# A change to a kernel

A Trainium2 kernel in Tile for eight cores. Each change is traced through the code before it is run; then its result is given, and at the end why.

## The inputs

From the reference program:

~~~python
kernel_name = 'mk_seq_postln_d1_jaxref_r8_a51fd0'
~~~

The reference program's inputs, by name, type and shape, before any split over the cores:

~~~text
L0_attn_x: bfloat16 [4, 1024, 128]
L0_attn_w_aq: bfloat16 [128, 8, 128]
L0_attn_w_ak: bfloat16 [128, 8, 128]
L0_attn_w_av: bfloat16 [128, 8, 128]
L0_attn_w_ao: bfloat16 [8, 128, 128]
L0_ffn_w1_w: bfloat16 [512, 128]
L0_ffn_w1_s: bfloat16 [512]
L0_ffn_w2_w: bfloat16 [512, 128]
L0_ffn_w2_s: bfloat16 [512]
L0_ffn_h1_w: bfloat16 [512, 512]
L0_ffn_h1_s: bfloat16 [512]
L0_ffn_h2_w: bfloat16 [512, 512]
L0_ffn_h2_s: bfloat16 [512]
L0_ffn_w3_w: bfloat16 [128, 512]
L0_ffn_w3_s: bfloat16 [128]
~~~

## The kernel

This version passes the check below.

~~~python
import numpy as np
import ml_dtypes
from contextlib import ExitStack
import concourse.bass as bass
from concourse import mybir
from concourse.libnrt import (
    PhysicalAddress,
    get_dma_mask_from_physical,
    logical_to_physical_core_id,
)
F32 = mybir.dt.float32
BF16 = mybir.dt.bfloat16
ACT = mybir.ActivationFunctionType
ALU = mybir.AluOpType
ENG = mybir.EngineType
NH = 4
T = 1024
EPS = 1e-5
ALL = ("core_a", "core_b", "hbm")
CHUNKS = {"W": (0, 4), "U": (4, 2), "V": (6, 2)}
def input_shard_spec():
    spec = {
        "L0_attn_x": (("core_a", "core_b"), None, None),
        "L0_attn_w_aq": (None, "hbm", None),
        "L0_attn_w_ak": (None, "hbm", None),
        "L0_attn_w_av": (None, "hbm", None),
        "L0_attn_w_ao": ("hbm", None, None),
    }
    for n in ("w1", "w2", "h1", "h2", "w3"):
        spec[f"L0_ffn_{n}_w"] = (ALL, None)
        spec[f"L0_ffn_{n}_s"] = (ALL,)
    return spec
def _tables():
    pos = np.arange(T, dtype=np.float64)
    freq = np.power(10000.0, -np.arange(64, dtype=np.float64) / 64)
    ang = freq[:, None] * pos[None, :]
    cos = np.cos(ang)
    sin = np.sin(ang)
    tab = np.zeros((128, 2, 2, 512), np.float64)
    for half in range(2):
        for row in (0, 64):
            tab[row : row + 64, half, 0] = cos[:, half * 512 : half * 512 + 512]
            tab[row : row + 64, half, 1] = sin[:, half * 512 : half * 512 + 512]
    pair = np.zeros((128, 2, 128))
    for r in range(8):
        for a in range(16):
            pair[r * 16 + a, 0, (r // 2) * 16 + a] = 1
            pair[r * 16 + a, 1, 64 + (r // 2) * 16 + a] = 1
    small = np.concatenate([np.eye(128), pair.reshape(128, 256)], axis=1)
    bf = ml_dtypes.bfloat16
    return np.ascontiguousarray(tab.reshape(128, 2048)).astype(bf), small.astype(bf)
def _score_tiles(q0, nq):
    tiles = []
    cur, width = [], 0
    off = [(J, max(0, J + 1 - q0)) for J in range(q0 + nq - 1)]
    for J, i0 in sorted(off, key=lambda p: p[1]):
        w = (nq - i0) * 128
        for t in tiles:
            if t[1] + w <= 512:
                t[0].append((J, i0, nq - i0, t[1]))
                t[1] += w
                break
        else:
            tiles.append([[(J, i0, nq - i0, 0)], w])
    diag = [(q0 + i, i, 1, i * 128) for i in range(nq)]
    if nq * 128 + tiles[-1][1] <= 512:
        short = tiles.pop()
        tiles.append([diag + [(J, i0, n, c + nq * 128) for J, i0, n, c in short[0]], nq * 128 + short[1]])
    else:
        tiles.append([diag, nq * 128])
    return tiles[-1:] + tiles[:-1]
def kernel(tc, ins, outs):
    nc = tc.nc
    out = outs[0]
    x = ins["L0_attn_x"]
    tab_np, small_np = _tables()
    tab_d = nc.inline_tensor(tab_np, name="rope_tab")
    small_d = nc.inline_tensor(small_np, name="small_tab")
    V, G = nc.vector, nc.gpsimd
    es = ExitStack()
    with es:
        const = es.enter_context(tc.tile_pool(name="const", bufs=1))
        work = es.enter_context(tc.tile_pool(name="work", bufs=2))
        dram = es.enter_context(tc.tile_pool(name="dram", bufs=1, space=bass.MemoryType.DRAM))
        ps_s = es.enter_context(tc.tile_pool(name="ps_s", bufs=2, space=bass.MemoryType.PSUM))
        ps_r = es.enter_context(tc.tile_pool(name="ps_r", bufs=4, space=bass.MemoryType.PSUM))
        rx, snd, fin, gat = {}, {}, {}, {}
        for c, (q0, nq) in CHUNKS.items():
            rx[c] = const.tile([128, nq, 128], BF16, name=f"rx{c}")
            snd[c] = const.tile([128, nq, 128], BF16, name=f"snd{c}")
            fin[c] = const.tile([128, nq // 2, 128], BF16, name=f"fin{c}")
            gat[c] = dram.tile([4, nq * 128, 128], BF16, name=f"gat{c}")
        wmine = const.tile([128, 704], BF16, name="wmine")
        wall = const.tile([128, 8, 704], BF16, name="wall")
        cc = es.enter_context(
            tc.collective(
                replica_groups=[list(range(8))],
                shared_outs=[*(t[:] for t in rx.values()), *(t[:] for t in gat.values()), wall[:]],
                sems=7,
            )
        )
        sem_rx = dict(zip("WUV", cc.sems[0:3]))
        sem_gat = dict(zip("WUV", cc.sems[3:6]))
        sem_w = cc.sems[6]
        small = const.tile([128, 384], BF16, name="small")
        tab = const.tile([128, 2, 2, 512], BF16, name="tab")
        xn = const.tile([128, 8, 128], BF16, name="xn")
        wq = const.tile([128, 512], BF16, name="wq")
        wk = const.tile([128, 512], BF16, name="wk")
        wv = const.tile([128, 512], BF16, name="wv")
        wo = const.tile([128, 4, 128], BF16, name="wo")
        w12 = const.tile([128, 128], BF16, name="w12")
        h12 = const.tile([128, 512], BF16, name="h12")
        w3n = const.tile([16, 512], BF16, name="w3n")
        s12 = const.tile([128, 1], BF16, name="s12")
        sh12 = const.tile([128, 1], BF16, name="sh12")
        s3 = const.tile([16, 1], BF16, name="s3")
        ident = small[:, 0:128]
        xr = x[0].rearrange("(k p) m -> p k m", p=128)
        col = lambda n: ins[f"L0_ffn_{n}_s"][:].rearrange("(p o) -> p o", o=1)
        nc.sync.dma_start(out=xn[:, 0:4], in_=xr[:, 0:4])
        nc.scalar.dma_start(out=small[:, 0:128], in_=small_d[:, 0:128])
        nc.scalar.dma_start(out=wk[:], in_=ins["L0_attn_w_ak"][:].rearrange("m h d -> m (h d)"))
        nc.sync.dma_start(out=wq[:], in_=ins["L0_attn_w_aq"][:].rearrange("m h d -> m (h d)"))
        nc.sync.dma_start(out=tab[:, 0], in_=tab_d[:, 0:1024])
        nc.sync.dma_start(out=wv[:], in_=ins["L0_attn_w_av"][:].rearrange("m h d -> m (h d)"))
        nc.sync.dma_start(out=wo[:], in_=ins["L0_attn_w_ao"][:].rearrange("h d m -> d h m"))
        nc.sync.dma_start(out=xn[:, 4:8], in_=xr[:, 4:8])
        nc.sync.dma_start(out=tab[:, 1], in_=tab_d[:, 1024:2048])
        nc.sync.dma_start(out=h12[0:64], in_=ins["L0_ffn_h1_w"][:])
        nc.sync.dma_start(out=h12[64:128], in_=ins["L0_ffn_h2_w"][:])
        nc.sync.dma_start(out=w12[0:64], in_=ins["L0_ffn_w1_w"][:])
        nc.sync.dma_start(out=w12[64:128], in_=ins["L0_ffn_w2_w"][:])
        nc.sync.dma_start(out=w3n[:], in_=ins["L0_ffn_w3_w"][:])
        nc.sync.dma_start(out=small[:, 128:384], in_=small_d[:, 128:384])
        warm = const.tile([128, 512], BF16, name="warm")
        V.memset(warm[:], 0.0)
        warm_f = const.tile([128, 1], F32, name="warm_f")
        nc.scalar.activation(out=warm_f[:], in_=warm[:, 0:1], func=ACT.Exp)
        mhalf = const.tile([128, 2, 1], F32, name="mhalf")
        G.memset(mhalf[:], -0.5)
        vp = const.tile([128, 8, 4, 130], BF16, name="vp")
        G.memset(vp[:, :, :, 128:130], 1.0)
        with nc.allow_non_contiguous_dma(reason="small scale vectors"):
            G.dma_start(out=s12[0:64], in_=col("w1"))
            G.dma_start(out=s12[64:128], in_=col("w2"))
            G.dma_start(out=sh12[0:64], in_=col("h1"))
            G.dma_start(out=sh12[64:128], in_=col("h2"))
            G.dma_start(out=s3[:], in_=col("w3"))
        def warmup(n):
            pt = ps_s.tile([128, 1024], F32, name="pwarm", tag="s")
            for _ in range(n):
                nc.tensor.matmul(pt[:, 0:512], lhsT=warm[:, 0:128], rhs=warm[:], start=True, stop=True)
        xT = const.tile([128, 1024], BF16, name="xT")
        rot = {
            kind: [const.tile([128, 2, 1024], BF16, name=f"{kind}r{p}") for p in range(2)] for kind in "qk"
        }
        wraw = {"q": wq, "k": wk}
        wvT = const.tile([128, 512], BF16, name="wvT")
        wvo = const.tile([128, 512], BF16, name="wvo")
        def evac(eng, out, in_):
            if eng is V:
                V.tensor_copy(out, in_)
            else:
                nc.scalar.copy(out=out, in_=in_)
        def xpose(hf, eng):
            pt = ps_r.tile([128, 512], BF16, name="pt", tag="r")
            for k in range(4):
                nc.tensor.transpose(pt[:, k * 128 : k * 128 + 128], xn[:, hf * 4 + k, :], ident)
            evac(eng, xT[:, hf * 512 : hf * 512 + 512], pt[:])
        def rope(kind, p, hf, eng=None, eng2=None):
            rhs = xT[:, hf * 512 : hf * 512 + 512]
            ab = work.tile([128, 2, 512], BF16, name="ab", bufs=3)
            t = work.tile([128, 2, 2, 512], BF16, name="ropet", bufs=3)
            def part(eo):
                def go():
                    pr = ps_r.tile([128, 512], F32, name="pr", tag="r")
                    for hh in range(2):
                        c = (2 * p + hh) * 128 + eo * 64
                        nc.tensor.matmul(
                            pr[hh * 64 : hh * 64 + 64, :], lhsT=wraw[kind][:, c : c + 64], rhs=rhs, start=True, stop=True
                        )
                    evac(eng if eo == 0 else eng2, ab[:, eo, :], pr[:])
                    V.tensor_tensor(
                        out=t[:, eo],
                        in0=ab[:, eo, :].rearrange("p (o n) -> p o n", o=1).to_broadcast([128, 2, 512]),
                        in1=tab[:, hf],
                        op=ALU.mult,
                    )
                    if eo == 1:
                        dst = rot[kind][p]
                        c = slice(hf * 512, hf * 512 + 512)
                        V.tensor_tensor(out=dst[:, 0, c], in0=t[:, 0, 0], in1=t[:, 1, 1], op=ALU.subtract)
                        G.tensor_tensor(out=dst[:, 1, c], in0=t[:, 1, 0], in1=t[:, 0, 1], op=ALU.add)
                return go
            return [part(0), part(1)]
        def vprep():
            pt = ps_r.tile([128, 512], BF16, name="pt", tag="r")
            for h in range(4):
                nc.tensor.transpose(pt[:, h * 128 : h * 128 + 128], wv[:, h * 128 : h * 128 + 128], ident)
            nc.scalar.copy(out=wvT[:], in_=pt[:])
        def vprep2():
            pw = ps_r.tile([128, 512], F32, name="pw", tag="r")
            for h in range(4):
                nc.tensor.matmul(
                    pw[:, h * 128 : h * 128 + 128], lhsT=wvT[:, h * 128 : h * 128 + 128], rhs=wo[:, h, :], start=True, stop=True
                )
            nc.scalar.copy(out=wvo[:], in_=pw[:])
        def vproj(k, eng=None):
            def go():
                pv_ = ps_r.tile([128, 512], F32, name="pvp", tag="r")
                nc.tensor.matmul(pv_[:], lhsT=xT[:, k * 128 : k * 128 + 128], rhs=wvo[:], start=True, stop=True)
                evac(eng, vp[:, k, :, 0:128], pv_[:].rearrange("p (h d) -> p h d", h=4))
            return go
        w12s = const.tile([128, 128], BF16, name="w12s")
        h12s = const.tile([128, 512], BF16, name="h12s")
        w3s = const.tile([16, 512], BF16, name="w3s")
        def wscale():
            V.tensor_scalar(out=w12s[:], in0=w12[:], scalar1=s12[:], scalar2=None, op0=ALU.mult)
            for dst, src, sc in ((h12s, h12, sh12), (w3s, w3n, s3)):
                V.tensor_scalar(
                    out=dst[:].rearrange("p (k R j) -> p k R j", k=4, R=8),
                    in0=src[:].rearrange("p (R k j) -> p k R j", k=4, R=8),
                    scalar1=sc[:],
                    scalar2=None,
                    op0=ALU.mult,
                )
        def wpose():
            pt = ps_r.tile([128, 704], BF16, name="ptw", tag="r")
            nc.tensor.transpose(pt[:, 0:128], w12s[:], ident)
            for k in range(4):
                nc.tensor.transpose(pt[:, 128 + k * 128 : 256 + k * 128], h12s[:, k * 128 : k * 128 + 128], ident)
            for k in range(4):
                nc.tensor.transpose(pt[:, 640 + k * 16 : 656 + k * 16], w3s[:, k * 128 : k * 128 + 128], small[0:16, 0:16])
            V.tensor_copy(wmine[:].rearrange("p (j n) -> p n j", j=16), pt[:].rearrange("p (n j) -> p n j", j=16))
            inc = cc.remote_dma_broadcast_einops(wall[:], wmine[:], remote_sem=sem_w, repeat="R p n -> S p R n")
            cc.wait_inc(sem_w, inc, acquire=[wall[:]])
        wallv = wall[:].rearrange("p R (j n) -> p n (R j)", j=16)
        def w_l1(which, c):
            return wallv[:, which * 4 + c, :]
        def w_h(which, k, c):
            return wallv[:, 8 + k * 8 + which * 4 + c, :]
        def w_o(k):
            return wallv[:, 40 + k, :]
        acc = {c: const.tile([128, nq, 128], F32, name=f"acc{c}") for c, (q0, nq) in CHUNKS.items()}
        def attn(c, p):
            q0, nq = CHUNKS[c]
            tiles = _score_tiles(q0, nq)
            P = work.tile([128, 4, 2, 512], BF16, name="P", bufs=2)
            qr, kr = rot["q"][p], rot["k"][p]
            where = {}
            spieces = []
            for n, (items, width) in enumerate(tiles):
                for J, i0, ni, o in items:
                    for i in range(ni):
                        where[J, i0 + i] = (n, o + i * 128)
                def score(n=n, items=items, width=width):
                    ps = ps_s.tile([128, 2, 512], F32, name="ps", tag="s")
                    for J, i0, ni, o in items:
                        for eo in range(2):
                            for hh in range(2):
                                rows = slice(hh * 64, hh * 64 + 64)
                                qc = (q0 + i0) * 128
                                nc.tensor.matmul(
                                    ps[:, hh, o : o + ni * 128],
                                    lhsT=kr[rows, eo, J * 128 : J * 128 + 128],
                                    rhs=qr[rows, eo, qc : qc + ni * 128],
                                    start=(eo == 0),
                                    stop=(eo == 1),
                                )
                    nc.scalar.activation(
                        out=P[:, n, :, 0:width], in_=ps[:, :, 0:width], func=ACT.Exp, scale=1.0 / 128
                    )
                    if n == 0:
                        dg = P[:, n, :, 0 : nq * 128].rearrange("p h (b i) -> p h b i", i=128)
                        G.affine_select(
                            out=dg,
                            in_=dg,
                            pattern=[[0, 2], [0, nq], [1, 128]],
                            compare_op=ALU.is_ge,
                            fill=0.0,
                            base=0,
                            channel_multiplier=-1,
                        )
                spieces.append(score)
            def pvpart(hh, i0):
                def go():
                    pv = ps_r.tile([128, 2, 256], F32, name="pv", tag="r")
                    h = 2 * p + hh
                    for s in range(2):
                        last = q0 + i0 + s
                        for J in range(last + 1):
                            n, o = where[J, i0 + s]
                            nc.tensor.matmul(
                                pv[:, s, 0:129],
                                lhsT=P[:, n, hh, o : o + 128],
                                rhs=vp[:, J, h, 0:129],
                                start=(J == 0),
                                stop=(J == last),
                            )
                    rinv = work.tile([128, 2, 1], F32, name="rinv")
                    V.reciprocal(rinv[:], pv[:, :, 128:129])
                    tmp = work.tile([128, 2, 128], F32, name="tmp", bufs=3)
                    V.tensor_tensor(
                        out=tmp[:], in0=pv[:, :, 0:128], in1=rinv[:].to_broadcast([128, 2, 128]), op=ALU.mult
                    )
                    ac = acc[c][:, i0 : i0 + 2, :]
                    if h == 0:
                        V.scalar_tensor_tensor(
                            out=ac, in0=xn[:, q0 + i0 : q0 + i0 + 2, :], scalar=0.5, in1=tmp[:], op0=ALU.mult, op1=ALU.add
                        )
                    elif h == 3:
                        V.tensor_tensor(out=snd[c][:, i0 : i0 + 2, :], in0=ac, in1=tmp[:], op=ALU.add)
                    else:
                        G.tensor_tensor(out=ac, in0=ac, in1=tmp[:], op=ALU.add)
                return go
            return spieces, [pvpart(hh, i0) for hh in range(2) for i0 in range(0, nq, 2)]
        def a2a(c):
            inc = cc.remote_dma_broadcast_einops(
                rx[c][:], snd[c][:], remote_sem=sem_rx[c], rearrange="R (S a) k m -> S (R a) k m"
            )
            cc.wait_inc(sem_rx[c], inc, acquire=[rx[c][:]])
        def layernorm(src, dst, nt):
            st = work.tile([128, 2, 6], F32, name="st")
            mv = work.tile([128, 2, 2], F32, name="mv")
            for t in range(nt):
                V.bn_stats(out=st[:, t, :], in_=src[:, t, :])
                V.bn_aggr(out=mv[:, t, :], in_=st[:, t, :])
            ve = work.tile([128, 2, 1], F32, name="ve")
            V.tensor_scalar(out=ve[:, 0:nt], in0=mv[:, 0:nt, 1:2], scalar1=EPS, scalar2=None, op0=ALU.add)
            rstd = work.tile([128, 2, 1], F32, name="rstd")
            G.tensor_tensor(out=rstd[:, 0:nt], in0=ve[:, 0:nt], in1=mhalf[:, 0:nt], op=ALU.pow)
            for t in range(nt):
                V.tensor_scalar(
                    out=dst[:, t, :], in0=src[:, t, :], scalar1=mv[:, t, 0:1], scalar2=rstd[:, t, :], op0=ALU.subtract, op1=ALU.mult
                )
        def ffn(c):
            q0, nq = CHUNKS[c]
            nt = nq // 2
            N = nt * 128
            S = {}
            def f_in():
                p1 = ps_r.tile([128, nt, 128], F32, name="p1", tag="r")
                rv = rx[c][:].rearrange("p (t o) m -> p t o m", o=2)
                for o in range(2):
                    nc.tensor.matmul(
                        p1[:], lhsT=small[:, 128 + o * 128 : 256 + o * 128], rhs=rv[:, :, o, :], start=(o == 0), stop=(o == 1)
                    )
                S["y"] = work.tile([128, nt, 128], BF16, name=f"y{c}")
                layernorm(p1, S["y"], nt)
            def f_t():
                pt = ps_r.tile([128, N], BF16, name="pt", tag="r")
                for t in range(nt):
                    nc.tensor.transpose(pt[:, t * 128 : t * 128 + 128], S["y"][:, t, :], ident)
                S["yT"] = work.tile([128, N], BF16, name=f"yT{c}")
                V.tensor_copy(S["yT"][:], pt[:])
                S["h"] = work.tile([128, 4, N], BF16, name=f"h0{c}")
            kk = 4 // nt
            parts = 2 if c == "V" else 1
            step = kk // parts
            def f_l1(k0):
                def go():
                    ab = ps_s.tile([128, 2, kk, N], F32, name="pab", tag="s")
                    for h in range(parts):
                        for which in range(2):
                            for k in range(h * step, h * step + step):
                                nc.tensor.matmul(
                                    ab[:, which, k, :], lhsT=w_l1(which, k0 + k), rhs=S["yT"][:], start=True, stop=True
                                )
                    for h in range(parts):
                        ks = slice(h * step, h * step + step)
                        th = work.tile([128, step, N], F32, name=f"th{step}")
                        nc.scalar.activation(out=th[:], in_=ab[:, 0, ks], func=ACT.Tanh, scale=0.5)
                        V.scalar_tensor_tensor(out=th[:], in0=th[:], scalar=1.0, in1=ab[:, 0, ks], op0=ALU.add, op1=ALU.mult)
                        V.scalar_tensor_tensor(
                            out=S["h"][:, k0 + h * step : k0 + h * step + step, :],
                            in0=th[:],
                            scalar=0.5,
                            in1=ab[:, 1, ks],
                            op0=ALU.mult,
                            op1=ALU.mult,
                        )
                return go
            def f_h(which):
                def go():
                    ph = ps_s.tile([128, 4, N], F32, name="ph", tag="s")
                    hn = work.tile([128, 4, N], BF16, name=f"h{which + 1}{c}")
                    w = 4 // parts
                    def first(o, k):
                        return k == 0 and (parts == 1 or o == 0)
                    def end(o, k):
                        return k == 3 and (parts == 1 or o == 3)
                    for kh in range(parts):
                        for o in range(4):
                            for k in range(kh * w, kh * w + w):
                                nc.tensor.matmul(
                                    ph[:, o, :], lhsT=w_h(which, k, o), rhs=S["h"][:, k, :], start=first(o, k), stop=end(o, k)
                                )
                    for oh in range(parts):
                        os_ = slice(oh * w, oh * w + w)
                        nc.scalar.activation(out=hn[:, os_], in_=ph[:, os_], func=ACT.Gelu)
                    S["h"] = hn
                return go
            def f_out():
                po = ps_r.tile([128, nt, 128], F32, name="po", tag="r")
                for t in range(nt):
                    for k in range(4):
                        nc.tensor.matmul(
                            po[:, t, :], lhsT=S["h"][:, k, t * 128 : t * 128 + 128], rhs=w_o(k), start=(k == 0), stop=(k == 3)
                        )
                z = work.tile([128, nt, 128], F32, name=f"z{c}")
                V.tensor_tensor(out=z[:], in0=po[:], in1=S["y"][:], op=ALU.add)
                layernorm(z, fin[c], nt)
                gather(c)
            return [f_in, f_t, *[f_l1(k0) for k0 in range(0, 4, kk)], f_h(0), f_h(1), f_out]
        def gather(c):
            q0, nq = CHUNKS[c]
            nt = nq // 2
            sem = sem_gat[c]
            for arm in tc.SwitchCoreId([ENG.Pool, ENG.SP]):
                r = arm.logical % 8
                dst_phys = logical_to_physical_core_id(arm.logical - r, arm.node_id_4, trn_type="TRN2")
                pa = PhysicalAddress.from_phys(dst_phys, node_id=arm.node_id_4)
                mask = get_dma_mask_from_physical(arm.pa.phys, dst_phys)
                dv = gat[c][:].rearrange("b (t o c a) m -> c o b a t m", t=nt, o=2, c=8, a=16)[r]
                cc.remote_dma(
                    dv, fin[c][:], remote_sem=sem, pid=pa.pnc, routing_id=pa.rid, dma_engine_mask=mask
                )
                if r == 0:
                    total = 0
                    for rr in range(8):
                        sp = logical_to_physical_core_id(arm.logical + rr, arm.node_id_4, trn_type="TRN2")
                        total += bin(get_dma_mask_from_physical(sp, dst_phys)).count("1")
                    cc.wait_inc(sem, total, acquire=[gat[c][:]])
                    ov = out[:, q0 * 128 : (q0 + nq) * 128, :].rearrange("b (s r) m -> s b (r m)", s=16)
                    iv = gat[c][:].rearrange("b (s r) m -> s b (r m)", s=16)
                    nc.sync.dma_start(out=ov, in_=iv)
        def mix(main, *fillers):
            fill = [f for fs in fillers for f in fs]
            n = len(main)
            done = 0
            for i, m in enumerate(main):
                m()
                want = (len(fill) * (i + 1)) // n
                while done < want:
                    fill[done]()
                    done += 1
        def run(*fs):
            for f in fs:
                f()
        warmup(6)
        xpose(0, None)
        ropes = {(k, p, hf): rope(k, p, hf, None, V if p else None) for hf in range(2) for p in range(2) for k in "kq"}
        (sw0, pw0), (sw1, pw1) = attn("W", 0), attn("W", 1)
        (su0, pu0), (su1, pu1) = attn("U", 0), attn("U", 1)
        (sv0, pv0), (sv1, pv1) = attn("V", 0), attn("V", 1)
        fw, fu, fv = ffn("W"), ffn("U"), ffn("V")
        vps = [vproj(k, (None, V)[k in (5, 7)]) for k in range(8)]
        R = ropes
        run(*R["k", 0, 0], *R["q", 0, 0])
        xpose(1, None)
        vprep()
        run(*R["k", 0, 1])
        vprep2()
        run(R["q", 0, 1][0], sw0[0], R["q", 0, 1][1], vps[0], sw0[1], vps[1], sw0[2], vps[2], vps[3])
        run(R["k", 1, 0][0], su0[0], pw0[0], R["k", 1, 0][1], vps[4], su0[1], pw0[1], R["q", 1, 0][0], su0[2])
        run(R["q", 1, 0][1], vps[5], pw0[2], pw0[3], sw1[0], pu0[0], R["k", 1, 1][0], sw1[1], pu0[1], R["k", 1, 1][1])
        run(sw1[2], sv0[0], vps[6], pw1[0], R["q", 1, 1][0], sv0[1], pw1[1], R["q", 1, 1][1], vps[7], pw1[2], sv0[2], pw1[3])
        a2a("W")
        run(sv0[3], pv0[0], su1[0], wscale, wpose, su1[1], pv0[1], su1[2])
        with tc.manual_schedule(engines={ENG.PE}):
            run(sv1[0], fw[0], pu1[0], sv1[1], pu1[1], sv1[2], fw[1])
            a2a("U")
            run(sv1[3], fw[2], pv1[0], fw[3])
            with tc.high_priority():
                run(pv1[1])
                a2a("V")
            run(fu[0], fw[4], fu[1], fu[2])
            with tc.high_priority():
                fv[0]()
            run(fw[5])
            with tc.high_priority():
                run(*fv[1:3])
            run(fu[3], fw[6])
            with tc.high_priority():
                run(fv[3])
            run(fu[4])
            with tc.high_priority():
                run(fv[4])
            run(fu[5])
            with tc.high_priority():
                run(fv[5])
~~~

## The check

Each version is built for the chip and then run in the instruction-level simulator with its race detector on. The run must end, and the outputs must be finite and agree with the reference within bounds. A version can fail by a data race, a semaphore race, a deadlock, NaN or inf, wrong values, a read of memory that it has not written, or a refusal by the build. The simulator fills memory that was never written with NaN and refuses most reads of bytes that still belong to an earlier tile. Tile gives a tile its slot at its first write; tiles of one tag take their slots in the order in which the code first writes them, while other ready work may be reordered; a deadlock over slots is found when the kernel is built. The race detector takes semaphore waits and drains, with what follows from them, as order. Queue order serves between TensorE's matmuls and transposes, except in the row-tile case below; on another engine it does not order a compute instruction's write after an earlier compute instruction's read, whatever the distance. It also counts as data races, when nothing orders them, two engines on one PSUM bank and 32-partition quadrant, reads included; two matmuls from different row tiles of one tiling mode into one bank and quadrant; and two Pool instructions in which different Q7 cores both read or both write the same 16 partitions, the cores being counted from each operand's start partition. A wait on an engine's compute instruction covers its earlier compute instructions. Most reads of SBUF or PSUM bytes last written under another tensor's name are refused, padding included.

## Change 1, to the kernel above

~~~diff
--- before.py
+++ after.py
@@ -88,20 +88,21 @@
         for c, (q0, nq) in CHUNKS.items():
             rx[c] = const.tile([128, nq, 128], BF16, name=f"rx{c}")
             snd[c] = const.tile([128, nq, 128], BF16, name=f"snd{c}")
-            fin[c] = const.tile([128, nq // 2, 128], BF16, name=f"fin{c}")
-            gat[c] = dram.tile([4, nq * 128, 128], BF16, name=f"gat{c}")
+        for g in range(2):
+            fin[g] = const.tile([128, 2, 128], BF16, name=f"fin{g}")
+            gat[g] = dram.tile([4, 512, 128], BF16, name=f"gat{g}")
         wmine = const.tile([128, 704], BF16, name="wmine")
         wall = const.tile([128, 8, 704], BF16, name="wall")
         cc = es.enter_context(
             tc.collective(
                 replica_groups=[list(range(8))],
                 shared_outs=[*(t[:] for t in rx.values()), *(t[:] for t in gat.values()), wall[:]],
-                sems=7,
+                sems=6,
             )
         )
         sem_rx = dict(zip("WUV", cc.sems[0:3]))
-        sem_gat = dict(zip("WUV", cc.sems[3:6]))
-        sem_w = cc.sems[6]
+        sem_gat = cc.sems[3:5]
+        sem_w = cc.sems[5]
         small = const.tile([128, 384], BF16, name="small")
         tab = const.tile([128, 2, 2, 512], BF16, name="tab")
         xn = const.tile([128, 8, 128], BF16, name="xn")
@@ -119,9 +120,9 @@
         xr = x[0].rearrange("(k p) m -> p k m", p=128)
         col = lambda n: ins[f"L0_ffn_{n}_s"][:].rearrange("(p o) -> p o", o=1)
         nc.sync.dma_start(out=xn[:, 0:4], in_=xr[:, 0:4])
-        nc.scalar.dma_start(out=small[:, 0:128], in_=small_d[:, 0:128])
         nc.scalar.dma_start(out=wk[:], in_=ins["L0_attn_w_ak"][:].rearrange("m h d -> m (h d)"))
-        nc.sync.dma_start(out=wq[:], in_=ins["L0_attn_w_aq"][:].rearrange("m h d -> m (h d)"))
+        nc.sync.dma_start(out=small[:, 0:128], in_=small_d[:, 0:128])
+        nc.scalar.dma_start(out=wq[:], in_=ins["L0_attn_w_aq"][:].rearrange("m h d -> m (h d)"))
         nc.sync.dma_start(out=tab[:, 0], in_=tab_d[:, 0:1024])
         nc.sync.dma_start(out=wv[:], in_=ins["L0_attn_w_av"][:].rearrange("m h d -> m (h d)"))
         nc.sync.dma_start(out=wo[:], in_=ins["L0_attn_w_ao"][:].rearrange("h d m -> d h m"))
@@ -155,7 +156,11 @@
         rot = {
             kind: [const.tile([128, 2, 1024], BF16, name=f"{kind}r{p}") for p in range(2)] for kind in "qk"
         }
-        wraw = {"q": wq, "k": wk}
+        weo = {kind: const.tile([128, 2, 2, 2, 64], BF16, name=f"weo{kind}") for kind in "kq"}
+        for kind, raw in (("k", wk), ("q", wq)):
+            w5 = raw[:].rearrange("m (p hh eo d) -> m p eo hh d", p=2, hh=2, eo=2)
+            for p in range(2):
+                V.tensor_copy(weo[kind][:, p], w5[:, p])
         wvT = const.tile([128, 512], BF16, name="wvT")
         wvo = const.tile([128, 512], BF16, name="wvo")
         def evac(eng, out, in_):
@@ -175,11 +180,9 @@
             def part(eo):
                 def go():
                     pr = ps_r.tile([128, 512], F32, name="pr", tag="r")
-                    for hh in range(2):
-                        c = (2 * p + hh) * 128 + eo * 64
-                        nc.tensor.matmul(
-                            pr[hh * 64 : hh * 64 + 64, :], lhsT=wraw[kind][:, c : c + 64], rhs=rhs, start=True, stop=True
-                        )
+                    nc.tensor.matmul(
+                        pr[:], lhsT=weo[kind][:, p, eo].rearrange("m a d -> m (a d)"), rhs=rhs, start=True, stop=True
+                    )
                     evac(eng if eo == 0 else eng2, ab[:, eo, :], pr[:])
                     V.tensor_tensor(
                         out=t[:, eo],
@@ -410,41 +413,34 @@
                         )
                 z = work.tile([128, nt, 128], F32, name=f"z{c}")
                 V.tensor_tensor(out=z[:], in0=po[:], in1=S["y"][:], op=ALU.add)
-                layernorm(z, fin[c], nt)
-                gather(c)
+                if c == "W":
+                    layernorm(z, fin[0], nt)
+                    gather(0)
+                else:
+                    layernorm(z, fin[1][:, "UV".index(c) : "UV".index(c) + 1, :], 1)
+                    if c == "V":
+                        gather(1)
             return [f_in, f_t, *[f_l1(k0) for k0 in range(0, 4, kk)], f_h(0), f_h(1), f_out]
-        def gather(c):
-            q0, nq = CHUNKS[c]
-            nt = nq // 2
-            sem = sem_gat[c]
+        def gather(g):
+            sem = sem_gat[g]
             for arm in tc.SwitchCoreId([ENG.Pool, ENG.SP]):
                 r = arm.logical % 8
                 dst_phys = logical_to_physical_core_id(arm.logical - r, arm.node_id_4, trn_type="TRN2")
                 pa = PhysicalAddress.from_phys(dst_phys, node_id=arm.node_id_4)
                 mask = get_dma_mask_from_physical(arm.pa.phys, dst_phys)
-                dv = gat[c][:].rearrange("b (t o c a) m -> c o b a t m", t=nt, o=2, c=8, a=16)[r]
+                dv = gat[g][:].rearrange("b (t o c a) m -> c o b a t m", t=2, o=2, c=8, a=16)[r]
                 cc.remote_dma(
-                    dv, fin[c][:], remote_sem=sem, pid=pa.pnc, routing_id=pa.rid, dma_engine_mask=mask
+                    dv, fin[g][:], remote_sem=sem, pid=pa.pnc, routing_id=pa.rid, dma_engine_mask=mask
                 )
                 if r == 0:
                     total = 0
                     for rr in range(8):
                         sp = logical_to_physical_core_id(arm.logical + rr, arm.node_id_4, trn_type="TRN2")
                         total += bin(get_dma_mask_from_physical(sp, dst_phys)).count("1")
-                    cc.wait_inc(sem, total, acquire=[gat[c][:]])
-                    ov = out[:, q0 * 128 : (q0 + nq) * 128, :].rearrange("b (s r) m -> s b (r m)", s=16)
-                    iv = gat[c][:].rearrange("b (s r) m -> s b (r m)", s=16)
+                    cc.wait_inc(sem, total, acquire=[gat[g][:]])
+                    ov = out[:, g * 512 : g * 512 + 512, :].rearrange("b (s r) m -> s b (r m)", s=16)
+                    iv = gat[g][:].rearrange("b (s r) m -> s b (r m)", s=16)
                     nc.sync.dma_start(out=ov, in_=iv)
-        def mix(main, *fillers):
-            fill = [f for fs in fillers for f in fs]
-            n = len(main)
-            done = 0
-            for i, m in enumerate(main):
-                m()
-                want = (len(fill) * (i + 1)) // n
-                while done < want:
-                    fill[done]()
-                    done += 1
         def run(*fs):
             for f in fs:
                 f()
@@ -469,24 +465,21 @@
         a2a("W")
         run(sv0[3], pv0[0], su1[0], wscale, wpose, su1[1], pv0[1], su1[2])
         with tc.manual_schedule(engines={ENG.PE}):
-            run(sv1[0], fw[0], pu1[0], sv1[1], pu1[1], sv1[2], fw[1])
+            run(sv1[0], pu1[0], fw[0], sv1[1], pu1[1])
             a2a("U")
-            run(sv1[3], fw[2], pv1[0], fw[3])
+            run(sv1[2], fw[1], pv1[0], fw[2], sv1[3], fw[3], fu[0])
             with tc.high_priority():
                 run(pv1[1])
                 a2a("V")
-            run(fu[0], fw[4], fu[1], fu[2])
+            run(fw[4], fu[1], fu[2])
             with tc.high_priority():
                 fv[0]()
             run(fw[5])
             with tc.high_priority():
                 run(*fv[1:3])
-            run(fu[3], fw[6])
+            run(fu[3], fw[6], fu[4])
             with tc.high_priority():
                 run(fv[3])
-            run(fu[4])
-            with tc.high_priority():
-                run(fv[4])
             run(fu[5])
             with tc.high_priority():
-                run(fv[5])
+                run(*fv[4:6])
~~~

### Trace

1. The hunks in order.
 - `fin` and `gat` go from three each to two: `[128,2,128]` and `[4,512,128]`. `sems` goes 7 to 6, with `sem_gat = cc.sems[3:5]` and `sem_w = cc.sems[5]`.
 - The loads of `small[:, 0:128]` and `wq` swap queues.
 - `weoq` and `weok` are new const tiles filled by V copies of `wq` and `wk`.
 - `rope` issues one 128-column matmul per half in place of two 64-column ones, into the same tag "r".
 - `f_out` normalises W into `fin[0]`, and U and V into the halves of `fin[1]`. `gather` takes g, and runs once for W and once for U and V together.
 - `mix` goes away; no printed line calls it.
 - In the manual PE block, the order of the `sv1`, `pu1`, `pv1`, `fw`, `fu` and `fv` pieces changes.

2. Collective setup. `cc.sems[0:3]` are the three rx semaphores, `[3:5]` the gather ones and `[5]` the weight one, which makes six. The shared outputs list three rx, two gat and `wall`. No index runs past the end. In SBUF, fin was 512+256+256 bytes per partition and is now 512+512, the same.

3. Load swap. `small[:, 0:128]` is read by `xpose` as `ident`, and `wq` by the V copies. Each read follows the only DMA that writes those bytes, and the change of queue only changes the issuer. Tile places the wait on each DMA. Closed.

4. The new weight layout. `w5 = raw[:].rearrange("m (p hh eo d) -> m p eo hh d", ...)`: column p·256+hh·128+eo·64+d goes to `weo[m,p,eo,hh,d]`. The old column was `(2*p+hh)*128 + eo*64`, the same number. Flattened `(a d)`, output partition hh·64+d receives the old product.
 - For p=1, eo=1, hh=1 the old c is 448, and the new source is 256+128+64=448.
 - The copy operands have three free dimensions, bf16 in SBUF on V, all legal. Both `p` halves are written before `rope` reads them.
 - The matmul is K=128, M=128, N=512 fp32, exactly one 2 KiB bank. `start=True` clears the bank over all four quadrants and overwrites all of them. The two column tiles are gone, so nothing else in that bank depends on them. Growth is 2 KiB of SBUF. Closed.

5. The gather mapping. With `t=2, o=2, c=8, a=16`, token = t·256+o·128+c·16+a.
 - W is unchanged at `out[:, 0:512]`.
 - In group 1, U is t=0, tokens 512 to 767, and V is t=1, tokens 768 to 1023. Formerly U stood at q0=4 (512) and V at q0=6 (768). They match.
 - `"UV".index(c)` gives 0 and 1. `layernorm` with nt=1 writes `dst[:, 0, :]` of the slice, so both halves of `fin[1]` are filled.
 - `gather(1)` runs inside `fv[5]`, the last piece, after `fu[5]`. Does the remote send see the U half? Both writers precede it in the code, and Tile tracks both.
 - Each semaphore has one round: eight senders, one `wait_inc` of the summed mask bits, on core 0 of the group. No second round can meet that wait.

6. PE block: the transfers. New order: `sv1[0], pu1[0], fw[0], sv1[1], pu1[1]`, then `a2a("U")`. For U, nq=2, so the list has hh=0 and hh=1. `pu1[1]` is h=3 and writes `snd["U"]`; the send follows. `a2a("V")` follows `pv1[1]`, again h=3. `fu[0]` reads `rx["U"]` after the wait of `a2a("U")`. These hold.

7. PE block: the ffn pieces. fw has indices 0 to 6 (two `f_l1`), and fu and fv have 0 to 5.
 - fw runs 0,1,2,3,4,5,6. fu runs 0,1,2,3,4,5. fv runs 0,1,2,3,4,5.
 - Each piece takes one PSUM tile, fills it on PE and empties it before the slot is needed again. None holds a slot waiting for a later piece. No cycle shows up.

8. PE block: the scores of V against its PV products. New: `run(sv1[2], fw[1], pv1[0], fw[2], sv1[3], fw[3], fu[0])`. Old: `sv1[3]` came before `pv1[0]`. Does `pv1[0]` need the fourth score tile? Run `_score_tiles(6, 2)`:
 - `off` has J=0..6. For J=0..5, i0=0 and w=256. For J=6, i0=1 and w=128.
 - Packing: [0,1] width 512, [2,3] width 512, [4,5] width 512, [6] width 128.
 - Diagonal 256 plus 128 is 384 ≤ 512, so the short tile merges with it and is moved to the front.
 - Result: n=0 diagonal and J=6, n=1 J=0,1, n=2 J=2,3, n=3 J=4,5. Four pieces, so `sv1[3]` exists and is the only writer of `P[:, 3]`, through its `Exp` activation.

9. Follow `pv1[0]` with hh=0, i0=0. For s=0, `last` is 6.
 - J=0 reads n=1 at column 0; J=3 reads n=2 at column 256.
 - J=4 has `where[4, 0] = (3, 0)`: `lhsT=P[:, 3, 0, 0:128]`.
 - J=5 is (3, 256). For s=1, J=4 and 5 are (3, 128) and (3, 384).
 So half 0 of `P[:, 3]`, all 512 columns, is read while `sv1[3]` stands two pieces later in the code.

10. Can Tile make this read wait for the later activation? Dependencies come from the tile access history in code order, so the read has no writer for these bytes, and the activation of `sv1[3]` becomes a write after that read. The PE order is also fixed by `manual_schedule`, so `sv1[3]`'s matmuls follow.

11. What lies in these bytes? Tag "P" has two slots, first written in the order W0, U0, W1, V0, U1, V1. W0, W1 and U1 share one slot; U0, V0 and V1 the other. V1 lands on V0's slot, where V0 wrote n=3 with its own exponentials. V1 has written n=0, 1 and 2 only. The bytes of n=3 still belong to the earlier tile V0, a read that the simulator refuses.

12. Weighing. The layout, gather and semaphore changes all close. The read of `P[:, 3]` by `pv1[0]` ahead of `sv1[3]` is certain on every schedule, because code order itself places it there. Were it let through, head 2 of chunk V would use head 0's weights and be wrong, but the refused read is met first. The forecast is a refused read of another tile's data.

Verdict before the run: it reads memory that it has not written, or goes out of bounds (chance of passing: 3 in 100).

### Result

The version read memory that it had not written, or went out of bounds.

~~~text
concourse.bass_interp.WorkerFailure: Worker process crashed during simulation: 2 (exit code 1), 3 (exit code 1), 4 (exit code 1), 5 (exit code 1), 6 (exit code 1), 7 (exit code 1), 8 (exit code 1)
Worker 2 raised RuntimeError: Attempt to read data for sbuf tensor P_217 (id: 69) accessed memory that's potentially conflicting with
- P_216 (line 252, id: 68)
(The other workers' errors are in this exception's `raised`, and on stderr.)
~~~

## Trying a fix

Steps 8 to 11 found this fault: `P_217` is likely V1's `P` tile and `P_216` V0's on the same slot, both made at line 252. `pv1[0]` reads `P[:, 3]` before `sv1[3]` writes it. The repair must put `sv1[3]` ahead of `pv1[0]`.

~~~diff
--- before.py
+++ after.py
@@ -468,5 +468,5 @@
             run(sv1[0], pu1[0], fw[0], sv1[1], pu1[1])
             a2a("U")
-            run(sv1[2], fw[1], pv1[0], fw[2], sv1[3], fw[3], fu[0])
+            run(sv1[2], fw[1], sv1[3], pv1[0], fw[2], fw[3], fu[0])
             with tc.high_priority():
                 run(pv1[1])
~~~

All four V1 score pieces now precede both `pv1` pieces, so every block named by `where` has its `Exp` before the read. U has three score tiles, all written before `pu1[0]`. The new position changes only the turns of tag "s", where each piece empties its own tile, so no slot cycle arises. No space or semaphore count changes. The remaining risk is a second fault hidden in the merged gather, whose mapping and counts close. Chance of passing: 90 in 100.

The patched version passed the check.

The pass confirms that `sv1[3]` ahead of `pv1[0]` removes the refused read and that no second fault shows in the simulator; the patched version was not run on a chip. The patch cures the fault, as the read gains its true writer. It gives up only the change's order of `sv1[3]` behind `pv1[0]` and `fw[2]`. By the code, moving `pv1[0]` behind `sv1[3]` would also serve.

## Why change 1 failed

The rule that decides is that Tile takes dependencies from code order, so a score tile's `Exp` orders a later PV read and never an earlier one. The checker then refuses most reads of bytes last written under another tile's name, this one included. Before the change `sv1[3]` stood directly ahead of `fw[2]` and `pv1[0]`, which protected the read. By the code a chip would take head 0's stale weights for key blocks 4 and 5 of head 2, in numerator and row sum alike (not run).

The trace in hindsight. The forecast was right. Steps 8 and 9 decided it by finding the fourth score tile and its reader, and step 11 named the stale owner. Those three hold on a recount, and so does the slot argument: `pu1[0]` and `pu1[1]` still need U1 when `sv1[0]` first writes V1. The pass of the patched version, which keeps the layout, gather and semaphore changes, settles steps 2 to 7 for the simulator. The trace named no second fault, and none showed.

To carry over. When pieces of a hand-ordered attention schedule move, list for each PV piece which score tiles its `where` entries name, and check that every one of those score pieces comes earlier in the code; a later one leaves the read with the rotated slot's old data.
